# A change to a kernel

A Trainium2 kernel in raw Bass. Each change is traced through the code before it is run; then its result is given, and at the end why.

## The inputs

The reference program's inputs, by name, type and shape:

~~~text
x: float32 [32, 64, 256]
ctx_1024: float32 [32, 64, 128]
pos_1xS: int32 [1, 64]
mask_BxS2_bk0: bool [32, 64]
mask_BxS_ik0: int32 [32, 64]
L0_xattn_ln_q_g: float32 [256]
L0_xattn_ln_q_b: float32 [256]
L0_xattn_Wq: float32 [256, 1024]
L0_xattn_Wkv: float32 [128, 2048]
L0_xattn_Wo: float32 [1024, 256]
L0_xattn_attn_gate: float32 [1]
L0_xattn_ln_ff_g: float32 [256]
L0_xattn_ln_ff_b: float32 [256]
L0_xattn_W1: float32 [256, 1024]
L0_xattn_W2: float32 [1024, 256]
L0_xattn_ff_gate: float32 [1]
L1_xattn_W_mem: float32 [256, 128]
L1_xattn_W_gate: float32 [256, 512]
L1_xattn_b_gate: float32 [256]
L1_xattn_norm_w: float32 [256]
L2_xattn_ln_in_w: float32 [256]
L2_xattn_ln_post_attn_w: float32 [256]
L2_xattn_ln_post_cross_w: float32 [256]
L2_xattn_v_qkv: float32 [256, 768]
L2_xattn_l_qkv: float32 [256, 768]
L2_xattn_v_dense: float32 [256, 256]
L2_xattn_l_dense: float32 [256, 256]
L2_xattn_cq_w: float32 [256, 128]
L2_xattn_ckv_w: float32 [128, 256]
L2_xattn_cdense_w: float32 [128, 256]
L2_xattn_v_gate: float32 [256, 688]
L2_xattn_v_up: float32 [256, 688]
L2_xattn_v_down: float32 [688, 256]
L2_xattn_l_gate: float32 [256, 688]
L2_xattn_l_up: float32 [256, 688]
L2_xattn_l_down: float32 [688, 256]
L3_xattn_ln_q_g: float32 [256]
L3_xattn_ln_q_b: float32 [256]
L3_xattn_Wq: float32 [256, 1024]
L3_xattn_Wkv: float32 [128, 2048]
L3_xattn_Wo: float32 [1024, 256]
L3_xattn_attn_gate: float32 [1]
L3_xattn_ln_ff_g: float32 [256]
L3_xattn_ln_ff_b: float32 [256]
L3_xattn_W1: float32 [256, 1024]
L3_xattn_W2: float32 [1024, 256]
L3_xattn_ff_gate: float32 [1]
~~~

## The kernel

This version passes the check below. Parts that the changes do not touch are left out, as marked.

~~~python
from contextlib import ExitStack
import numpy as np
import concourse.bass as bass
from concourse import mybir
ALU = mybir.AluOpType
ACT = mybir.ActivationFunctionType
AX = mybir.AxisListType
F32 = mybir.dt.float32
F32R = mybir.dt.float32r
BF16 = mybir.dt.bfloat16
I32 = mybir.dt.int32
U8 = mybir.dt.uint8
P = 128
BATCH = 32
SEQ = 64
TOK = BATCH * SEQ
D = 256
DC = D // P
CTX = 128
TILES = TOK // P
SORTED = TILES + 1
BT = 2
BLK = BT * P
NB = TOK // BLK
BB = BLK // SEQ
HEADS = 16
PAIRS = HEADS // 2
# ... lines 28 to 56 left out
    def __init__(self, core, name, banks, jobs):
        self.banks = banks
        self.full = [core.sem(f"{name}_full{b}") for b in banks]
        self.empty = [core.sem(f"{name}_empty{b}") for b in banks]
        self.at, fills, drains = {}, [0] * len(banks), [0] * len(banks)
        for n, (job, d) in enumerate(jobs):
            b = n % len(banks)
            self.at[job] = (b, fills[b], drains[b], d)
            fills[b] += 1
            drains[b] += d
        self.fills, self.drains = fills, drains
    def bank(self, job):
        return self.banks[self.at[job][0]]
    def full_of(self, job):
        return self.full[self.at[job][0]]
    def empty_of(self, job):
        return self.empty[self.at[job][0]]
    def filled(self, job, t):
        b, fills, _, _ = self.at[job]
        return t * self.fills[b] + fills + 1
# ... lines 77 to 79 left out
    def drained(self, job, t):
        b, _, drains, d = self.at[job]
        return t * self.drains[b] + drains + d
# ... lines 83 to 89 left out
def f32(part):
    return part.bitcast(F32)
# ... lines 92 to 94 left out
class Core:
    def __init__(self, nc, ctx, dram, out):
        self.nc, self.ctx, self.dram, self.out = nc, ctx, dram, out
        def sb(name, shape, dt=F32):
            return ctx.enter_context(nc.sbuf_tensor(name, shape, dt))
# ... lines 100 to 111 left out
        self.vm = sb("vm", [P, TILES + BT])
        self.not_vm = sb("not_vm", [P, TILES + BT])
        self.rope = sb("rope", [P, 32])
        self.rank = sb("rank", [P, TILES], I32)
        self.pick = sb("pick", [P, SORTED], I32)
# ... lines 117 to 130 left out
        self.low = -(-nc.sbuf_base // 64) * 64
        self.high = nc.sbuf_top // 64 * 64
        self.psum = ctx.enter_context(nc.psum_tensor("psum", [P, 8, 512], F32))
# ... lines 134 to 145 left out
    def sem(self, name):
        self.phase_sems.append(self.nc.alloc_semaphore(name=name))
        return self.phase_sems[-1]
# ... lines 149 to 162 left out
        at = [self.low_end[n]]
        def place(name, shape, dt=F32):
            size = int(np.prod(shape[1:])) * (2 if dt == BF16 else 4)
            size = -(-size // 64) * 64
            t = self.nc.alloc_sbuf_tensor_at(f"p{n}_{name}", shape, dt, offset=at[0])
            at[0] += size
            assert at[0] <= self.high_start[n], (n, name, at[0], self.high_start[n])
            return t
# ... lines 171 to 175 left out
class NextWeights:
    def __init__(self, core, n):
        self.core, self.n = core, n
        if n < len(WEIGHTS):
            self.landed = core.sem(f"w{n}_landed")
            self.high_done = core.sem(f"w{n}_high_done")
            self.low_done = core.sem(f"w{n}_low_done")
# ... lines 183 to 189 left out
    def split(self, pool, t, ready):
        if self.n >= len(WEIGHTS):
            return
        c = CHUNK[self.n]
        h, l = self.core.weights[self.n]
        at = bass.ds(t * c, c)
        raw = self.core.w_raw[:, 0:c]
        pool.wait_ge(self.landed, 16 * t + 16)
        pool.wait_ge(ready, 1)
        pool.tensor_copy(h[:, at], raw).then_inc(self.high_done, 1)
        pool.wait_ge(self.high_done, t + 1)
        pool.tensor_tensor(l[:, at], raw, f32(h[:, at]), ALU.subtract).then_inc(self.low_done, 1)
class Norm:
    def __init__(self, core, n, kind, eps, xn, ring, last_job, ready=None):
        self.core, self.kind, self.eps, self.xn, self.ring, self.last = core, kind, eps, xn, ring, last_job
        self.stats_done = core.sem(f"n{n}_stats")
        self.mean_done = core.sem(f"n{n}_mean")
        self.var_done = core.sem(f"n{n}_var")
        self.rstd_done = core.sem(f"n{n}_rstd")
        self.xn_done = core.sem(f"n{n}_xn")
        self.steps = 1 if kind == "layer" else 3
        self.outs = 2 * BT if kind == "experts" else BT
    def stats(self, dve, t, src=None):
        c = self.core
        for k in range(BT):
            row = c.x[:, bass.ds(t * BT + k, 1), :].squeeze(1) if src is None else src[:, k, :]
# ... lines 216 to 236 left out
    def normalise(self, dve, t):
# ... lines 238 to 241 left out
        for k in range(BT):
            row = c.x[:, bass.ds(t * BT + k, 1), :].squeeze(1)
# ... lines 244 to 252 left out
    def scale_rows(self, act, t):
# ... lines 254 to 257 left out
        for k in range(BT):
            row = c.x[:, bass.ds(t * BT + k, 1), :].squeeze(1)
            act.activation(self.xn[:, k, 0, :], row, ACT.Copy, scale=c.rstd[:, k:k + 1]).then_inc(self.xn_done, 1)
class Turned:
    def __init__(self, core, n, norm, ring, jobs, y, xh, xl, gain, shift):
        self.core, self.norm, self.ring, self.jobs = core, norm, ring, jobs
        self.y, self.xh, self.xl, self.gain, self.shift = y, xh, xl, gain, shift
        self.high_done = core.sem(f"t{n}_high")
        self.split_done = core.sem(f"t{n}_split")
# ... lines 267 to 269 left out
        for j, job in enumerate(self.jobs):
# ... lines 271 to 280 left out
        for j, job in enumerate(self.jobs):
# ... lines 282 to 290 left out
    def high(self, act, t):
        n = len(self.jobs)
        for j, job in enumerate(self.jobs):
            part = slice(j * DC, (j + 1) * DC)
            act.wait_ge(self.ring.empty_of(job), self.ring.drained(job, t))
            act.activation(self.xh[:, part, :], self.y[:, part, :], ACT.Copy).then_inc(self.high_done, 1)
    def low(self, eng, t):
        n = len(self.jobs)
        for j, job in enumerate(self.jobs):
            part = slice(j * DC, (j + 1) * DC)
            eng.wait_ge(self.high_done, n * t + j + 1)
            eng.tensor_tensor(self.xl[:, part, :], self.y[:, part, :], f32(self.xh[:, part, :]), ALU.subtract)\
               .then_inc(self.split_done, 1)
    def split(self, dve, t):
        n = len(self.jobs)
        for j, job in enumerate(self.jobs):
            part = slice(j * DC, (j + 1) * DC)
            dve.wait_ge(self.ring.empty_of(job), self.ring.drained(job, t))
            dve.tensor_copy(self.xh[:, part, :], self.y[:, part, :]).then_inc(self.high_done, 1)
            dve.wait_ge(self.high_done, n * t + j + 1)
            dve.tensor_tensor(self.xl[:, part, :], self.y[:, part, :], f32(self.xh[:, part, :]), ALU.subtract)\
               .then_inc(self.split_done, 1)
# ... lines 313 to 315 left out
        for j, job in enumerate(self.jobs):
# ... lines 317 to 325 left out
        for j, job in enumerate(self.jobs):
# ... lines 327 to 340 left out
def keep_clock(pe, core, bank, n):
    for _ in range(n):
        pe.matmul(core.psum[:, bank, :], core.ident_b[:, :], wide(core.causal[:, :], 1, 8), start=True, stop=True)
class Softmax:
    def __init__(self, core, n, place, ring, read_job, banks=(0, 2)):
        self.core, self.ring, self.read_job, self.banks = core, ring, read_job, banks
        self.e = place("e", [P, BT, HEADS, SEQ])
        self.top = place("top", [P, BT, HEADS])
        self.total = place("total", [P, BT, HEADS])
        self.inverse = place("inverse", [P, BT, HEADS])
        self.scored = core.sem(f"s{n}_scored")
        self.top_done = core.sem(f"s{n}_top")
        self.less_done = core.sem(f"s{n}_less")
        self.exp_done = core.sem(f"s{n}_exp")
        self.total_done = core.sem(f"s{n}_total")
        self.inverse_done = core.sem(f"s{n}_inverse")
        self.ready = core.sem(f"s{n}_ready")
    def scores(self, k):
        at = self.banks[k]
        return self.core.psum[:, at:at + 2, :].rearrange("p b (h j) -> p (b h) j", j=SEQ)
    def less_top(self, dve, t, k):
        dve.wait_ge(self.scored, BT * t + k + 1)
        dve.tensor_reduce(self.top[:, k, :], self.scores(k), AX.X, ALU.max).then_inc(self.top_done, 1)
        dve.wait_ge(self.top_done, BT * t + k + 1)
        if not first(t):
            job = self.read_job[k]
            dve.wait_ge(self.ring.full_of(job), self.ring.filled(job, t - 1))
        dve.tensor_tensor(self.e[:, k], self.scores(k), wide(self.top[:, k, :], 2, SEQ), ALU.subtract)\
           .then_inc(self.less_done, 1)
    def exp(self, act, t, k):
        act.wait_ge(self.less_done, BT * t + k + 1)
        act.activation(self.e[:, k], self.e[:, k], ACT.Exp).then_inc(self.exp_done, 1)
    def sums(self, dve, t, k):
        dve.wait_ge(self.exp_done, BT * t + k + 1)
        dve.tensor_reduce(self.total[:, k, :], self.e[:, k], AX.X, ALU.add).then_inc(self.total_done, 1)
        dve.wait_ge(self.total_done, BT * t + k + 1)
        dve.reciprocal(self.inverse[:, k, :], self.total[:, k, :]).then_inc(self.inverse_done, 1)
    def divide(self, pool, t, k):
# ... lines 379 to 384 stand in the diff
        job = f"pt{k}{i}"
# ... lines 386 to 393 left out
        job = f"pt{k}{i}"
# ... lines 395 to 397 left out
def output_high(act, core, ring, job, dst, src, done, t):
    act.wait_ge(ring.full_of(job), ring.filled(job, t))
    act.activation(dst, src, ACT.Copy).then_inc(done, 1)
def output_low(dve, core, ring, job, dst, src, high, done, count, t):
    dve.wait_ge(done, count)
    dve.tensor_tensor(dst, src, f32(high), ALU.subtract).then_inc(ring.empty_of(job), 1)
# ... lines 404 to 406 left out
    for dst, src in zip(buf, (core.ctx_h, core.ctx_l)):
        dve.tensor_scalar(dst[:, :], f32(src[:, block_tokens(t)]), 1.0, None, ALU.mult).then_inc(sem, 1)
def setup(core):
    nc, dram = core.nc, core.dram
    place = core.placer(0)
    raw_ctx = place("raw_ctx", [P, TILES, CTX])
    mask8 = place("mask8", [P, TILES, SEQ // 4], I32)
    maskf = place("maskf", [P, TILES, SEQ])
    half_f = place("half_f", [P, P])
    types = place("types", [P, 2, TILES], I32)
    typef = place("typef", [P, 2, TILES])
# ... lines 418 to 429 stand in the diff
        return tables_sb[0:rows, a - KEPT:a - KEPT + n]
    loaded, tables, landed = core.sem("loaded"), core.sem("tables"), [core.sem(f"w0_landed{c}") for c in range(4)]
# ... lines 432 to 440 stand in the diff
    per = TILES // GROUPS
# ... lines 442 to 444 left out
    with nc.Block() as block:
# ... lines 446 to 457 left out
        def _(pool):
            pool.memset(mask8[:, :, :], 0).then_inc(blank, 1)
            pool.memset(half_f[:, :], 0.0).then_inc(blank, 1)
            pool.memset(core.x[:, TILES:TILES + BT, :], 0.0).then_inc(core.begun, 1)
            pool.memset(core.spare[:, :], 0.0).then_inc(zeroed, 1)
# ... lines 463 to 474 stand in the diff
            pool.tensor_tensor(core.hm4[:, :], core.col("hm8")[:, 0:4], core.col("hm8")[:, 4:8], ALU.add).then_inc(zeroed, 1)
            pool.tensor_tensor(core.hm8[:, :], core.col("hm16")[:, 0:8], core.col("hm16")[:, 8:16], ALU.add).then_inc(zeroed, 1)
            pool.tensor_copy(core.half_sel[:, :], half_f[:, :]).then_inc(zeroed, 1)
            pool.tensor_copy(maskf[:, :, :], mask8[:, :, :].bitcast(U8)).then_inc(mask_done, 1)
            pool.wait_ge(mask_done, 1)
            pool.memset(core.mask_row[:, TILES:TILES + BT, :], 0.0).then_inc(mask_done, 1)
            pool.tensor_scalar(core.mask_row[:, 0:TILES, :], maskf[:, :, :], -1.0, -MASKED, ALU.add, ALU.mult).then_inc(mask_done, 1)
# ... lines 482 to 484 left out
        def _(pe):
            pe.wait_ge(loaded, 16)
            pe.wait_ge(tables, 16 * 8)
            for g in range(GROUPS):
                for i in range(per):
                    done = pe.transpose(core.psum[:, g, i * P:(i + 1) * P], raw_ctx[:, g * per + i, :], core.col("ident"))
# ... lines 491 to 506 stand in the diff
            at, _ = COLS["batch_sel"]
            for rows in (slice(0, 2), slice(SEQ, SEQ + 2)):
# ... lines 509 to 522 left out
        def _(dve):
            n = 0
            def chained(ins):
                nonlocal n
                n += 1
                ins.then_inc(steps, 1)
                dve.wait_ge(steps, n)
            dve.wait_ge(tables, 16 * 8)
            chained(dve.tensor_copy(posf[:, 0, :], pos[:, :]))
            chained(dve.tensor_scalar(posf[:, 1, :], posf[:, 0, :], 0.0, float(SEQ), ALU.is_lt, ALU.mult))
            chained(dve.tensor_tensor(posf[:, 2, :], posf[:, 1, :], posf[:, 0, :], ALU.add))
            chained(dve.tensor_scalar(posf[:, 0, :], posf[:, 2, :], 0.0, float(SEQ - 1), ALU.max, ALU.min))
            dve.tensor_scalar(onehot[:, :], posf[:, 0, :], table("tcol", SEQ), None, ALU.is_equal).then_inc(rope_done, 1)
# ... lines 536 to 565 stand in the diff
                dve.tensor_tensor(l[:, part], raw_w[:, part], f32(h[:, part]), ALU.subtract).then_inc(kept, 1)
def gated_attention(core, n, gate):
    nc, psum = core.nc, core.psum
    place = core.placer(n)
# ... lines 570 to 580 left out
    pt = place("pt", [P, BT, PAIRS, P])
    oh = place("oh", [P, PAIRS, BLK], F32R)
    ol = place("ol", [P, PAIRS, BLK], F32R)
    ring_x = Ring(core, f"x{n}", (2,), [("xt", 1)])
# ... lines 585 to 588 left out
    ring2 = Ring(core, f"o{n}", (6, 7),
                 [(f"{w}{k}{i}", 1) for k in range(BT) for w in ("pt", "av") for i in range(2)])
# ... lines 591 to 594 left out
    turned = Turned(core, n, norm, ring_x, ["xt"], y, xh, xl, f"g{n}", f"b{n}")
    soft = Softmax(core, n, place, ring2, ["pt01", "pt11"], (0, 0))
    following = NextWeights(core, n + 1)
    copied, out_high, started, masked, passed, wo_high, wo_split, placed, cleared, gathered = (
        core.sem(f"{s}{n}") for s in ("copied", "out_high", "started", "masked", "passed", "wo_high", "wo_split", "placed", "cleared",
                                      "gathered"))
# ... lines 601 to 914 left out
    nc, psum = core.nc, core.psum
    place = core.placer(n)
# ... lines 917 to 924 left out
    ring = Ring(core, f"f{n}", tuple(range(6)), [("xt", 1)] + [(f"h{i}", 1) for i in range(4)] + [("w2", 1)])
# ... lines 926 to 928 left out
    turned = Turned(core, n, norm, ring, ["xt"], y, xh, xl, f"g{n}", f"b{n}")
    following = NextWeights(core, n + 1)
# ... lines 931 to 1037 left out
    nc, psum = core.nc, core.psum
    place = core.placer(n)
# ... lines 1040 to 1048 left out
    pt = place("pt", [P, BT, P])
# ... lines 1050 to 1052 left out
    ring2 = Ring(core, "m2_", (4, 5, 6, 7), [("pt", 1), ("ct", 1), ("cx", 1), ("gt", 1)])
# ... lines 1054 to 1056 left out
    following = NextWeights(core, n + 1)
    sems = ("copied", "rows_ready", "x_high", "x_split", "top_done", "exp_done", "total_done", "inverse_done", "prob_ready",
            "ct_high", "fused_done", "zeroed")
    (copied, rows_ready, x_high, x_split, top_done, exp_done, total_done, inverse_done, prob_ready,
     ct_high, fused_done, zeroed) = (core.sem(f"m_{s}") for s in sems)
# ... lines 1062 to 1128 left out
                    done = pe.transpose(psum[:, ring2.bank("pt"), tile(k)], prob[:, k, :, :], core.col("ident"))
# ... lines 1130 to 1288 left out
def add_experts(dve, core, ring, jobs, mixed, t):
    for k, job in enumerate(jobs):
        row = core.x[:, bass.ds(BT * t + k, 1), :].squeeze(1)
# ... lines 1292 to 1294 left out
    for k, job in enumerate(jobs):
        row = core.x[:, bass.ds(BT * t + k, 1), :].squeeze(1)
# ... lines 1297 to 1301 left out
def self_attention(core, n):
    nc, psum = core.nc, core.psum
    place = core.placer(n)
    XC = 2 * DC
    HD = D // HEADS
# ... lines 1307 to 1312 left out
    pt = place("pt", [P, BT, PAIRS, P])
    oh, ol = (place(s, [P, DC, BLK], F32R) for s in ("oh", "ol"))
    ring_x = Ring(core, "sx_", (0, 1), [("xv", 1), ("xo", 1)])
    ring1 = Ring(core, "s1_", (4, 5), [("qk0", 1), ("qk1", 1), ("rt0", 2), ("v0", 2), ("rt1", 2), ("v1", 2)])
    ring2 = Ring(core, "s2_", (6, 7),
                 [("pt00", 1), ("pt01", 1), ("av0", 1), ("pt10", 1), ("pt11", 1), ("av1", 1), ("d0", 1), ("d1", 1)])
# ... lines 1319 to 1321 left out
    turned = Halved(core, n, norm, ring_x, ["xv", "xo"], None, xh, xl, f"g{n}", None)
    soft = Softmax(core, n, place, ring2, ["pt01", "pt11"])
    following = NextWeights(core, n + 1)
# ... lines 1325 to 1330 stand in the diff
            sweep(sp, lambda: following.load(sp, 0), lambda u: following.load(sp, u), lambda: None)
        @block.gpsimd
        def _(pool):
            def rotate(t):
                for k in range(BT):
                    pool.wait_ge(ring1.empty_of(f"qk{k}"), ring1.drained(f"qk{k}", t))
                    pool.tensor_tensor(turned_qk[:, k, :], by_cos[:, k, :], by_sin[:, k, :], ALU.add).then_inc(rotated, 1)
            def late(t):
                rotate(t)
                norm.invert(pool, t + 1)
# ... lines 1341 to 1349 stand in the diff
        def _(pe):
# ... lines 1351 to 1406 left out
            def project_out(t, k):
                job = f"d{k}"
                pe.wait_ge(ring2.empty_of(f"av{k}"), ring2.drained(f"av{k}", t))
# ... lines 1410 to 1414 left out
            def turn_rows(t):
# ... lines 1416 to 1421 stand in the diff
                keep_clock(pe, core, 7, 3)
                for k in range(BT):
                    project_qk(0, k)
                keep_clock(pe, core, 7, 6)
                turn_qk(0, 0)
                project_values(0, 0)
                turn_qk(0, 1)
                score(0, 0)
                project_values(0, 1)
# ... lines 1431 to 1437 stand in the diff
                project_qk(u, 1)
# ... lines 1439 to 1448 left out
                for k in range(BT):
# ... lines 1450 to 1456 stand in the diff
                for k in range(BT):
# ... lines 1458 to 1513 left out
        def _(dve):
# ... lines 1515 to 1520 left out
            def rotate(t, k):
# ... lines 1522 to 1531 left out
                dve.tensor_tensor(sin[:, :, half:HD], src[:, :, 0:half], wide(core.rope[:, HD + half:2 * HD], 1, heads), ALU.mult)\
                   .then_inc(ring1.empty_of(job), 1)
            def outputs(t, k):
# ... lines 1535 to 1540 stand in the diff
                turned.low_of_bank(dve, 0)
                for k in range(BT):
                    rotate(0, k)
                norm.stats(dve, 1)
                norm.normalise(dve, 1)
                dve.wait_ge(cleared, 1)
                keep_values(copy, 1, 0, 0)
                soft.less_top(dve, 0, 0)
                keep_values(copy, 1, 0, 1)
                soft.less_top(dve, 0, 1)
# ... lines 1551 to 1556 stand in the diff
                outputs(u - 1, 0)
                rotate(u, 1)
# ... lines 1559 to 1565 left out
                soft.sums(dve, u, 0)
# ... lines 1567 to 1572 stand in the diff
            sweep(dve, head, step, tail)
def cross_attention(core, n):
    nc, psum = core.nc, core.psum
    place = core.placer(n)
    HD = P // HEADS
# ... lines 1578 to 1586 left out
    pt = place("pt", [P, BT, PAIRS, P])
    oh, ol = (place(s, [P, BLK], F32R) for s in ("oh", "ol"))
    ring_x = Ring(core, "cx_", (4,), [("xt", 1)])
    ring1 = Ring(core, "c1_", (5,), [("q", 1), ("v0", 2), ("v1", 2)])
    ring_k = Ring(core, "ck_", (4, 5), [("k0", 1), ("k1", 1)])
    ring2 = Ring(core, "c2_", (6, 7),
                 [("pt00", 1), ("pt01", 1), ("pt10", 1), ("pt11", 1), ("av0", 1), ("av1", 1), ("cd", 1)])
    cq = [w.rearrange("p (c m) -> p c m", c=DC) for w in core.weight(n, "cq")]
# ... lines 1595 to 1603 stand in the diff
        def _(sp):
            sweep(sp, lambda: following.load(sp, 0), lambda u: following.load(sp, u), lambda: None)
        @block.gpsimd
        def _(pool):
            def bring_context(t):
                if not first(t):
                    pool.wait_ge(ring1.full_of("v1"), ring1.filled("v1", t - 1))
                for dst, src in zip((ch_b, cl_b), (core.ctx_h, core.ctx_l)):
                    pool.tensor_copy(dst[:, :], f32(src[:, block_tokens(t)])).then_inc(copied, 1)
            def scatter(t):
                pool.wait_ge(ring2.empty_of("cd"), ring2.drained("cd", t))
# ... lines 1615 to 1636 stand in the diff
            def project_keys(t):
                for job, before, last in (("k0", ring_x, "xt"), ("k1", ring1, "v1")):
                    if not first(t):
                        pe.wait_ge(before.empty_of(last), before.drained(last, t if job == "k0" else t - 1))
# ... lines 1641 to 1669 left out
            def weigh(t, k):
                job = f"av{k}"
                for i in range(2):
# ... lines 1673 to 1688 stand in the diff
                done.then_inc(ring2.full_of("cd"), 1)
            def turn_rows(t):
                if first(t):
                    pe.wait_ge(ring_k.empty_of("k0"), ring_k.drained("k0", 0))
                else:
                    pe.wait_ge(ring_k.empty_of("k0"), ring_k.drained("k0", t - 1))
                turned.transpose(pe, t)
            def head():
# ... lines 1697 to 1707 left out
                keep_clock(pe, core, 7, 6)
# ... lines 1709 to 1723 stand in the diff
                weigh(u - 1, 1)
                project_values(u, 1)
                project_keys(u + 1)
# ... lines 1727 to 1733 stand in the diff
                    weigh(NB - 1, k)
                project_out(NB - 1)
            sweep(pe, head, step, tail)
        def keep_values(copy, b, t, k):
            job = f"v{k}"
            src = psum[64 * b:64 * b + 64, ring1.bank(job), 0:P].rearrange("p (a e s d) -> p a e s d", a=4, e=2, s=2)
            for s in range(2):
                dst = vals[64 * s:64 * s + 64, 2 * k + b, :, :].rearrange("p a (e w) -> p a e w", e=2)
                copy(job, ring1.filled(job, t) if s == 0 else None, dst[:, :, :, s * HD:(s + 1) * HD], src[:, :, :, s, :], s == 1)
        @block.scalar
        def _(act):
# ... lines 1745 to 1754 left out
            def spread_keys(t):
                act.wait_ge(ring_k.full_of("k0"), ring_k.filled("k0", t))
                src = psum[:, ring_k.bank("k0"), 0:BLK].rearrange("p (b j) -> p b j", b=BB)
                for h in range(SHARE):
# ... lines 1759 to 1765 stand in the diff
                turned.scale(act, 0)
                turned.high(act, 0)
                keep_queries(0)
                norm.scale_rows(act, 1)
                act.wait_ge(cleared, 1)
                keep_values(copy, 0, 0, 0)
                soft.exp(act, 0, 0)
                turned.scale(act, 1)
# ... lines 1774 to 1782 stand in the diff
                soft.exp(act, u, 0)
                keep_output(u - 1, 0)
                keep_values(copy, 0, u, 0)
                turned.scale(act, u + 1)
# ... lines 1787 to 1795 stand in the diff
                    keep_output(NB - 1, k)
            sweep(act, head, step, tail)
        @block.vector
        def _(dve):
# ... lines 1800 to 1805 left out
            def spread_keys(t):
                dve.wait_ge(ring_k.full_of("k1"), ring_k.filled("k1", t))
                src = psum[:, ring_k.bank("k1"), 0:BLK].rearrange("p (b j) -> p b j", b=BB)
# ... lines 1809 to 1816 stand in the diff
                dve.tensor_tensor(rows, psum[:, ring2.bank("cd"), :].rearrange("p (k d) -> p k d", k=BT), rows, ALU.add)\
                   .then_inc(ring2.empty_of("cd"), 1)
            def head():
                norm.stats(dve, 0)
                spread_keys(0)
                turned.low(dve, 0)
                norm.stats(dve, 1)
                dve.wait_ge(cleared, 1)
# ... lines 1825 to 1847 stand in the diff
                    outputs(NB - 1, k)
                residual(NB - 1)
            sweep(dve, head, step, tail)
def experts(core, n):
    nc, psum = core.nc, core.psum
    place = core.placer(n)
# ... lines 1854 to 1862 left out
    ring_x = Ring(core, "ex_", (0,), [("xt", 1)])
# ... lines 1864 to 1866 left out
    turned = Turned(core, n, norm, ring_x, ["xt"], None, xh, xl, f"g{n}", None)
    following = NextWeights(core, n + 1)
# ... lines 1869 to 1997 left out
                    done = dve.scalar_tensor_tensor(xl[:, t % 2, c, :], psum[:, ring_x.bank("xt"), c * BLK:(c + 1) * BLK],
                                                    core.col(f"g{n}")[:, c:c + 1], f32(xh[:, t % 2, c, :]), ALU.mult, ALU.subtract)
# ... lines 2000 to 2033 left out
        core = Core(nc, ctx, dram, out)
# ... lines 2035 to 2052 left out
def _pack(a):
# ... lines 2054 to 2078 left out
        at, n = COLS[name]
# ... lines 2080 to 2094 left out
    inv = (1.0 / 10000.0 ** (np.arange(0, 16, 2, dtype=np.float32) / 16)).astype(np.float32)
    ang = np.outer(np.arange(SEQ, dtype=np.float32), inv).astype(np.float32)
    at, _ = COLS["cossin"]
# ... lines 2098 to 2104 left out
    after = np.concatenate([types[:, 1:], np.zeros((BATCH, 1), types.dtype)], 1)
# ... lines 2106 to 2110 left out
def kernel(**inputs):
# ... lines 2112 to 2115 left out
    dram = {k: nc.dram_tensor(f"in_{k}", v.shape, mybir.dt.from_np(v.dtype), kind="ExternalInput").ap() for k, v in packed.items()}
# ... lines 2117 to 2120 left out
~~~

## The check

Each version is built for the chip and then run in the instruction-level simulator with its race detector on. The run must end, and the outputs must be finite and agree with the reference within bounds. A version can fail by a data race, a semaphore race, a deadlock, NaN or inf, wrong values, a read of memory that it has not written, or a refusal by the build. The simulator fills memory that was never written with NaN and refuses most reads of bytes that still belong to an earlier tile. The race detector takes semaphore waits and drains, with what follows from them, as order. Queue order serves between TensorE's matmuls and transposes, except in the row-tile case below; on another engine it does not order a compute instruction's write after an earlier compute instruction's read, whatever the distance. It also counts as data races, when nothing orders them, two engines on one PSUM bank and 32-partition quadrant, reads included; two matmuls from different row tiles of one tiling mode into one bank and quadrant; and two Pool instructions in which different Q7 cores both read or both write the same 16 partitions, the cores being counted from each operand's start partition. A wait on an engine's compute instruction covers its earlier compute instructions. Most reads of SBUF or PSUM bytes last written under another tensor's name are refused, padding included.

## Change 1, to the kernel above

~~~diff
--- before.py
+++ after.py
@@ -379,6 +379,31 @@
         pool.wait_ge(self.inverse_done, BT * t + k + 1)
         pool.tensor_tensor(self.e[:, k], self.e[:, k], wide(self.inverse[:, k, :], 2, SEQ), ALU.mult)\
             .then_inc(self.ready, 1)
+class Undivided(Softmax):
+    def __init__(self, core, n, place, ring, read_job, head_cols, banks=(0, 2)):
+        super().__init__(core, n, place, ring, read_job, banks)
+        self.inv, self.out = (place(s, [P, BT, head_cols]) for s in ("inv", "out"))
+        self.ready = self.exp_done
+        self.inv_done = core.sem(f"s{n}_inv")
+        self.out_high = core.sem(f"s{n}_out_high")
+        self.out_low = core.sem(f"s{n}_out_low")
+    def divide_output(self, dve, t, k, job, n):
+        at = self.core.psum[:, self.ring.bank(job), :]
+        dve.wait_ge(self.ring.full_of(job), self.ring.filled(job, t))
+        dve.wait_ge(self.out_low, BT * t + k + 1)
+        dve.reciprocal(self.inv[:, k, :], at[:, n:2 * n]).then_inc(self.inv_done, 1)
+        dve.wait_ge(self.inv_done, BT * t + k + 1)
+        dve.tensor_tensor(self.out[:, k, :], at[:, 0:n], self.inv[:, k, :], ALU.mult).then_inc(self.ring.empty_of(job), 1)
+    def high(self, act, t, k, job, dst):
+        act.wait_ge(self.ring.empty_of(job), self.ring.drained(job, t))
+        act.activation(dst, self.out[:, k, :], ACT.Copy).then_inc(self.out_high, 1)
+    def begin(self, pool):
+        pool.sem_inc(self.out_low, BT)
+    def low_ready(self, t, k):
+        return BT + BT * t + k + 1
+    def low(self, pool, t, k, dst, high):
+        pool.wait_ge(self.out_high, BT * t + k + 1)
+        pool.tensor_tensor(dst, self.out[:, k, :], f32(high), ALU.subtract).then_inc(self.out_low, 1)
 def turn_probabilities(pe, core, soft, ring, t, k):
     pe.wait_ge(soft.ready, BT * t + k + 1)
     for i in range(2):
@@ -418,12 +443,6 @@
     pos = place("pos", [SEQ, P], I32)
     posf = place("posf", [SEQ, 3, P])
     onehot = place("onehot", [SEQ, P])
-    row_i = place("row_i", [P, P], I32)
-    row, later, ones, is_v, is_o = (place(s, [P, P]) for s in ("row", "later", "ones", "is_v", "is_o"))
-    totals = place("totals", [P, 2, P])
-    thr, sel = (place(s, [P, SORTED]) for s in ("thr", "sel"))
-    count, base, base_rows = (place(s, [P, 1]) for s in ("count", "base", "base_rows"))
-    rank_v, rank_o = (place(s, [P, TILES]) for s in ("rank_v", "rank_o"))
     tables_sb = place("tables", [P, NCOLS - KEPT])
     def table(name, rows=P):
         a, n = COLS[name]
@@ -432,9 +451,8 @@
     x_landed = core.sem("x_landed")
     turned, kept = core.sem("ctx_turned"), core.sem("ctx_kept")
     w_high, ctx_high, steps, rope_done = core.sem("w0_high"), core.sem("ctx_high"), core.sem("setup_steps"), core.sem("rope_done")
-    tanh_done, zeroed = core.sem("tanh_done"), core.sem("pad_zeroed")
+    tanh_done, zeroed, sel_done = core.sem("tanh_done"), core.sem("pad_zeroed"), core.sem("sel_done")
     mask_done, pool_low, blank = core.sem("mask_done"), core.sem("w0_pool_low"), core.sem("blank")
-    rows_made, types_set, summed, total_kept, ranked = (core.sem(s) for s in ("rows_made", "types_set", "summed", "total_kept", "ranked"))
     n_chunks = len(landed)
     wc = (WCOLS[0] - W_ATT["wo"]) // n_chunks
     GROUPS = 4
@@ -463,12 +481,6 @@
             pool.memset(f32(core.ctx_pad), 0.0).then_inc(zeroed, 1)
             pool.memset(core.vm[:, TILES:TILES + BT], 0.0).then_inc(zeroed, 1)
             pool.memset(core.not_vm[:, TILES:TILES + BT], 0.0).then_inc(zeroed, 1)
-            pool.iota(row_i[:, :], [[1, P]], base=0, channel_multiplier=0).then_inc(rows_made, 1)
-            pool.memset(ones[:, :], 1.0).then_inc(rows_made, 1)
-            pool.memset(is_v[:, :], 0.0).then_inc(rows_made, 1)
-            pool.memset(is_o[:, :], 0.0).then_inc(rows_made, 1)
-            pool.wait_ge(rows_made, 4)
-            pool.tensor_copy(row[:, :], row_i[:, :]).then_inc(rows_made, 1)
             pool.wait_ge(tables, 16 * 8)
             pool.tensor_copy(core.ident_b[:, :], core.col("ident")).then_inc(zeroed, 1)
             pool.tensor_copy(core.causal[:, :], table("causal")).then_inc(zeroed, 1)
@@ -491,16 +503,6 @@
                 done.then_inc(turned, 1)
             pe.wait_ge(rope_done, 1)
             pe.matmul(core.psum[:, 4, 0:32], onehot[:, :], table("cossin", SEQ), start=True, stop=True).then_inc(turned, 1)
-            pe.wait_ge(types_set, 4)
-            for i, kind in enumerate((is_v, is_o)):
-                done = pe.matmul(core.psum[:, 5, i * P:(i + 1) * P], kind[:, :], ones[:, :], start=True, stop=True)
-            done.then_inc(summed, 1)
-            pe.wait_ge(total_kept, 1)
-            for i, kind in enumerate((is_v, is_o)):
-                at = slice(i * TILES, (i + 1) * TILES)
-                pe.matmul(core.psum[:, 6, at], later[:, :], kind[:, 0:TILES], start=True, stop=False)
-                pe.matmul(core.psum[:, 6, at], totals[:, i, :], later[:, 0:TILES], start=False, stop=True)
-            pe.matmul(core.psum[:, 6, 2 * TILES:2 * TILES + 1], totals[:, 0, :], ones[:, 0:1], start=True, stop=True).then_inc(summed, 1)
         @block.scalar
         def _(act):
             act.wait_ge(blank, 2)
@@ -536,30 +538,13 @@
             chained(dve.tensor_copy(typef[:, :, :], types[:, :, :]))
             chained(dve.tensor_scalar(typef[:, :, :], typef[:, :, :], 1.0, None, ALU.is_equal))
             chained(dve.tensor_tensor(core.vm[:, 0:TILES], typef[:, 0, :], typef[:, 1, :], ALU.mult))
-            chained(dve.tensor_scalar(core.not_vm[:, 0:TILES], core.vm[:, 0:TILES], -1.0, 1.0, ALU.mult, ALU.add))
-            dve.wait_ge(rows_made, 5)
-            dve.tensor_copy(is_v[:, 0:TILES], core.vm[:, 0:TILES]).then_inc(types_set, 1)
-            dve.tensor_copy(is_o[:, 0:TILES], core.not_vm[:, 0:TILES]).then_inc(types_set, 1)
-            dve.tensor_scalar(later[:, :], row[:, :], table("tcol"), None, ALU.is_gt).then_inc(types_set, 1)
-            dve.tensor_scalar(thr[:, :], row[:, 0:SORTED], float(P), None, ALU.mult).then_inc(types_set, 1)
+            dve.tensor_scalar(core.not_vm[:, 0:TILES], core.vm[:, 0:TILES], -1.0, 1.0, ALU.mult, ALU.add).then_inc(sel_done, 1)
             for g in range(GROUPS):
                 part = slice(g * per * P, (g + 1) * per * P)
                 dve.wait_ge(ctx_high, g + 1)
                 dve.tensor_tensor(core.ctx_l[:, part], core.psum[:, g, :], f32(core.ctx_h[:, part]), ALU.subtract).then_inc(kept, 1)
             dve.wait_ge(turned, GROUPS + 1)
             dve.tensor_copy(core.rope[:, :], core.psum[:, 4, 0:32]).then_inc(kept, 1)
-            dve.wait_ge(summed, 1)
-            dve.tensor_copy(totals[:, :, :], core.psum[:, 5, 0:2 * P]).then_inc(total_kept, 1)
-            dve.wait_ge(summed, 2)
-            chained(dve.tensor_copy(count[:, :], core.psum[:, 6, 2 * TILES:2 * TILES + 1]))
-            chained(dve.tensor_scalar(sel[:, :], thr[:, :], count[:, 0:1], None, ALU.is_lt))
-            dve.tensor_scalar(core.pick[:, :], sel[:, :], -1.0, 1.0, ALU.mult, ALU.add).then_inc(ranked, 1)
-            chained(dve.tensor_reduce(base[:, :], sel[:, :], AX.X, ALU.add))
-            chained(dve.tensor_scalar(base_rows[:, :], base[:, :], float(P), None, ALU.mult))
-            chained(dve.tensor_tensor(rank_v[:, :], core.psum[:, 6, 0:TILES], core.vm[:, 0:TILES], ALU.mult))
-            chained(dve.scalar_tensor_tensor(rank_o[:, :], core.psum[:, 6, TILES:2 * TILES], base_rows[:, 0:1], core.not_vm[:, 0:TILES],
-                                             ALU.add, ALU.mult))
-            dve.tensor_tensor(core.rank[:, :], rank_v[:, :], rank_o[:, :], ALU.add).then_inc(ranked, 1)
             for c in range(1, n_chunks):
                 part = slice(c * wc, (c + 1) * wc)
                 dve.wait_ge(w_high, c + 1)
@@ -1325,6 +1310,13 @@
     probs = lambda c, s: 4 * (s // 2) + 2 * c + s % 2
     rotated, out_high, cleared, mixed, passed = (core.sem(f"{s}{n}") for s in ("rotated", "out_high", "cleared", "mixed", "passed"))
     tile = lambda k: slice(k * P, (k + 1) * P)
+    row_i, at_i = place("row_i", [P, P], I32), place("at_i", [P, 1], I32)
+    row, later, ones, is_v, is_o = (place(s, [P, P]) for s in ("row", "later", "ones", "is_v", "is_o"))
+    at_f, count, base, base_rows = (place(s, [P, 1]) for s in ("at_f", "count", "base", "base_rows"))
+    totals = place("totals", [P, 2, P])
+    thr, sel = (place(s, [P, SORTED]) for s in ("thr", "sel"))
+    rank_v, rank_o = (place(s, [P, TILES]) for s in ("rank_v", "rank_o"))
+    rows_made, types_set, summed, total_kept, ranked = (core.sem(s) for s in ("rows_made", "types_set", "summed", "total_kept", "ranked"))
     with nc.Block() as block:
         @block.sync
         def _(sp):
@@ -1341,9 +1333,23 @@
                 following.split(pool, t, cleared)
                 soft.divide(pool, t, 0)
                 soft.divide(pool, t, 1)
+            def set_types():
+                pool.iota(row_i[:, :], [[1, P]], base=0, channel_multiplier=0).then_inc(rows_made, 1)
+                pool.iota(at_i[:, :], [[0, 1]], base=0, channel_multiplier=1).then_inc(rows_made, 1)
+                pool.memset(is_v[:, :], 0.0).then_inc(rows_made, 1)
+                pool.memset(is_o[:, :], 0.0).then_inc(rows_made, 1)
+                pool.memset(ones[:, :], 1.0).then_inc(types_set, 1)
+                pool.wait_ge(rows_made, 4)
+                pool.tensor_copy(row[:, :], row_i[:, :]).then_inc(rows_made, 1)
+                pool.tensor_copy(at_f[:, :], at_i[:, :]).then_inc(rows_made, 1)
+                pool.tensor_copy(is_v[:, 0:TILES], core.vm[:, 0:TILES]).then_inc(types_set, 1)
+                pool.tensor_copy(is_o[:, 0:TILES], core.not_vm[:, 0:TILES]).then_inc(types_set, 1)
+                pool.wait_ge(rows_made, 6)
+                pool.tensor_scalar(thr[:, :], row[:, 0:SORTED], float(P), None, ALU.mult).then_inc(types_set, 1)
             def head():
                 norm.invert(pool, 0)
                 pool.memset(vals[:, :, :, :, :], 0.0).then_inc(cleared, 1)
+                set_types()
                 late(0)
             sweep(pool, head, late, lambda: None)
         @block.tensor
@@ -1416,6 +1422,18 @@
                 if not first(t):
                     pe.wait_ge(soft.less_done, BT * t - BT + 1)
                 turned.transpose(pe, t)
+            def sum_types():
+                pe.wait_ge(types_set, 4)
+                for i, kind in enumerate((is_v, is_o)):
+                    done = pe.matmul(psum[:, 7, i * P:(i + 1) * P], kind[:, :], ones[:, :], start=True, stop=True)
+                done.then_inc(summed, 1)
+            def rank_types():
+                pe.wait_ge(total_kept, 2)
+                for i, kind in enumerate((is_v, is_o)):
+                    at = slice(i * TILES, (i + 1) * TILES)
+                    pe.matmul(psum[:, 3, at], later[:, :], kind[:, 0:TILES], start=True, stop=False)
+                    pe.matmul(psum[:, 3, at], totals[:, i, :], later[:, 0:TILES], start=False, stop=True)
+                pe.matmul(psum[:, 3, 2 * TILES:2 * TILES + 1], totals[:, 0, :], ones[:, 0:1], start=True, stop=True).then_inc(summed, 1)
             def head():
                 keep_clock(pe, core, 7, 12)
                 turn_rows(0)
@@ -1431,7 +1449,7 @@
                 score(0, 1)
                 keep_clock(pe, core, 7, 6)
                 turn_rows(1)
-                keep_clock(pe, core, 7, 6)
+                sum_types()
             def step(u):
                 project_qk(u, 0)
                 turn_probabilities(pe, core, soft, ring2, u - 1, 0)
@@ -1450,7 +1468,8 @@
                     project_out(u - 1, k)
             def tail():
                 pe.wait_ge(soft.less_done, BT * NB)
-                keep_clock(pe, core, 3, 14)
+                rank_types()
+                keep_clock(pe, core, 2, 10)
                 for k in range(BT):
                     turn_probabilities(pe, core, soft, ring2, NB - 1, k)
                     weigh(NB - 1, k)
@@ -1535,6 +1554,23 @@
                 output_low(dve, core, ring2, f"av{k}", ol[:, :, tile(k)],
                            psum[:, ring2.bank(f"av{k}"), 0:D].rearrange("p (c t) -> p c t", c=DC), oh[:, :, tile(k)], out_high,
                            BT * t + k + 1, t)
+            def rank_rows():
+                dve.wait_ge(summed, 2)
+                dve.wait_ge(types_set, 4)
+                dve.tensor_copy(count[:, :], psum[:, 3, 2 * TILES:2 * TILES + 1]).then_inc(ranked, 1)
+                dve.tensor_tensor(rank_v[:, :], psum[:, 3, 0:TILES], core.vm[:, 0:TILES], ALU.mult).then_inc(ranked, 1)
+                dve.wait_ge(ranked, 2)
+                dve.tensor_scalar(sel[:, :], thr[:, :], count[:, 0:1], None, ALU.is_lt).then_inc(ranked, 1)
+                dve.wait_ge(ranked, 3)
+                dve.tensor_scalar(core.pick[:, :], sel[:, :], -1.0, 1.0, ALU.mult, ALU.add).then_inc(ranked, 1)
+                dve.tensor_reduce(base[:, :], sel[:, :], AX.X, ALU.add).then_inc(ranked, 1)
+                dve.wait_ge(ranked, 5)
+                dve.tensor_scalar(base_rows[:, :], base[:, :], float(P), None, ALU.mult).then_inc(ranked, 1)
+                dve.wait_ge(ranked, 6)
+                dve.scalar_tensor_tensor(rank_o[:, :], psum[:, 3, TILES:2 * TILES], base_rows[:, 0:1], core.not_vm[:, 0:TILES],
+                                         ALU.add, ALU.mult).then_inc(ranked, 1)
+                dve.wait_ge(ranked, 7)
+                dve.tensor_tensor(core.rank[:, :], rank_v[:, :], rank_o[:, :], ALU.add).then_inc(ranked, 1)
             def head():
                 norm.stats(dve, 0)
                 norm.normalise(dve, 0)
@@ -1551,6 +1587,10 @@
                 turned.low_of_bank(dve, 1)
                 for k in range(BT):
                     soft.sums(dve, 0, k)
+                dve.wait_ge(summed, 1)
+                dve.tensor_copy(totals[:, :, :], psum[:, 7, 0:2 * P]).then_inc(total_kept, 1)
+                dve.wait_ge(rows_made, 6)
+                dve.tensor_scalar(later[:, :], row[:, :], at_f[:, 0:1], None, ALU.is_gt).then_inc(total_kept, 1)
             def step(u):
                 rotate(u, 0)
                 norm.stats(dve, u + 1)
@@ -1567,6 +1607,7 @@
                 add_experts(dve, core, ring2, ("d0", "d1"), mixed, u - 1)
                 soft.sums(dve, u, 1)
             def tail():
+                rank_rows()
                 for k in range(BT):
                     outputs(NB - 1, k)
                 add_experts(dve, core, ring2, ("d0", "d1"), mixed, NB - 1)
@@ -1595,9 +1636,10 @@
     ckv, cd = core.weight(n, "ckv"), core.weight(n, "cd")
     norm = Norm(core, n, "rms", "eps6", xn, ring_x, "xt")
     turned = Turned(core, n, norm, ring_x, ["xt"], y, xh, xl, f"g{n}", None)
-    soft = Softmax(core, n, place, ring2, ["pt01", "pt11"])
+    soft = Undivided(core, n, place, ring2, ["pt01", "pt11"], P)
+    per_head = place("per_head", [P, 2, 2, 2, HD])
     following = NextWeights(core, n + 1)
-    copied, out_high, cleared, passed = (core.sem(f"{s}{n}") for s in ("copied", "out_high", "cleared", "passed"))
+    copied, cleared, passed, selected = (core.sem(f"{s}{n}") for s in ("copied", "cleared", "passed", "selected"))
     tile = lambda k: slice(k * P, (k + 1) * P)
     with nc.Block() as block:
         @block.sync
@@ -1615,22 +1657,34 @@
                 for i in range(BT * t, BT * t + BT):
                     pool.indirect_dma_start(core.sorted_in[:, :], bass.IndirectOffsetOnAxis(ap=core.rank[:, i:i + 1], axis=0),
                                             core.x[:, i, :], None).then_inc(core.scattered, 16)
+            def low_outputs(t):
+                for k in range(BT):
+                    soft.low(pool, t, k, ol[:, tile(k)], oh[:, tile(k)])
             def late(t):
                 bring_context(t)
                 norm.invert(pool, t + 1)
-                following.split(pool, t, cleared)
+                if t:
+                    low_outputs(t - 1)
+                turned.low(pool, t + 1)
                 if t >= 2:
                     scatter(t - 2)
-                soft.divide(pool, t, 0)
-                soft.divide(pool, t, 1)
+                following.split(pool, t, cleared)
             def head():
                 norm.invert(pool, 0)
                 pool.memset(vals[:, :, :, :], 0.0).then_inc(cleared, 1)
+                pool.memset(per_head[:, :, :, :, :], 0.0).then_inc(selected, 1)
+                soft.begin(pool)
+                pool.wait_ge(selected, 1)
+                for e in range(2):
+                    for s in range(2):
+                        pool.memset(per_head[64 * s:64 * s + 64, e, e, s, :], 1.0).then_inc(selected, 1)
+                pool.wait_ge(selected, 5)
                 late(0)
             head()
             for t in range(1, NB):
                 late(t)
             scatter(NB - 2)
+            low_outputs(NB - 1)
             scatter(NB - 1)
         @block.tensor
         def _(pe):
@@ -1673,16 +1727,20 @@
                     pe.wait_ge(ring2.empty_of(f"pt{k}{i}"), ring2.drained(f"pt{k}{i}", t))
                 pe.wait_ge(ring1.empty_of(f"v{k}"), ring1.drained(f"v{k}", t))
                 pe_wait_free(pe, ring2, job, t)
+                pe.wait_ge(selected, 5)
                 for b in range(2):
                     for e in range(2):
                         for s in range(4):
                             done = pe.matmul(psum[32 * s:32 * s + 32, ring2.bank(job), b * SEQ:(b + 1) * SEQ],
                                              vals[:, 2 * k + b, s, 32 * e:32 * e + 32], pt[:, k, 2 * s + e, b * SEQ:(b + 1) * SEQ],
                                              start=e == 0, stop=e == 1)
+                for e in range(2):
+                    for s in range(4):
+                        done = pe.matmul(psum[32 * s:32 * s + 32, ring2.bank(job), P:2 * P], per_head[:, e, :, :, :],
+                                         pt[:, k, 2 * s + e, :], start=e == 0, stop=e == 1)
                 done.then_inc(ring2.full_of(job), 1)
             def project_out(t):
-                for k in range(BT):
-                    pe.wait_ge(ring2.empty_of(f"av{k}"), ring2.drained(f"av{k}", t))
+                pe.wait_ge(soft.out_low, soft.low_ready(t, BT - 1))
                 pe_wait_free(pe, ring2, "cd", t)
                 for k in range(BT):
                     done = three(pe, psum[:, ring2.bank("cd"), k * D:(k + 1) * D], [o[:, tile(k)] for o in (oh, ol)], cd, True, True)
@@ -1709,15 +1767,15 @@
                 project_keys(1)
             def step(u):
                 pe.wait_ge(soft.less_done, BT * u - BT + 1)
-                keep_clock(pe, core, 0, 8)
+                keep_clock(pe, core, 0, 4)
                 project_queries(u)
-                keep_clock(pe, core, 1, 3)
+                keep_clock(pe, core, 1, 2)
                 score(u, 0)
                 turn_probabilities(pe, core, soft, ring2, u - 1, 0)
                 score(u, 1)
                 turn_probabilities(pe, core, soft, ring2, u - 1, 1)
                 pe.wait_ge(ring_k.empty_of("k0"), ring_k.drained("k0", u))
-                keep_clock(pe, core, ring_x.bank("xt"), 4)
+                keep_clock(pe, core, ring_x.bank("xt"), 2)
                 weigh(u - 1, 0)
                 project_values(u, 0)
                 turn_rows(u + 1)
@@ -1727,7 +1785,7 @@
                 project_out(u - 1)
             def tail():
                 pe.wait_ge(soft.less_done, BT * NB)
-                keep_clock(pe, core, 3, 8)
+                keep_clock(pe, core, 3, 2)
                 for k in range(BT):
                     turn_probabilities(pe, core, soft, ring2, NB - 1, k)
                 for k in range(BT):
@@ -1759,7 +1817,7 @@
                     done = act.activation(keys[:, :, h, :], src, ACT.Copy, scale=core.hm8[:, h:h + 1])
                 done.then_inc(ring_k.empty_of("k0"), 1)
             def keep_output(t, k):
-                output_high(act, core, ring2, f"av{k}", oh[:, tile(k)], psum[:, ring2.bank(f"av{k}"), 0:P], out_high, t)
+                soft.high(act, t, k, f"av{k}", oh[:, tile(k)])
             def head():
                 spread_keys(0)
                 norm.scale_rows(act, 0)
@@ -1774,9 +1832,9 @@
                 turned.high(act, 1)
                 keep_values(copy, 0, 0, 1)
                 spread_keys(1)
-                soft.exp(act, 0, 1)
             def step(u):
                 keep_queries(u)
+                soft.exp(act, u - 1, 1)
                 keep_probabilities(act, core, ring2, pt, u - 1, 0)
                 norm.scale_rows(act, u + 1)
                 keep_probabilities(act, core, ring2, pt, u - 1, 1)
@@ -1787,9 +1845,9 @@
                 turned.high(act, u + 1)
                 keep_output(u - 1, 1)
                 keep_values(copy, 0, u, 1)
-                soft.exp(act, u, 1)
                 spread_keys(u + 1)
             def tail():
+                soft.exp(act, NB - 1, 1)
                 for k in range(BT):
                     keep_probabilities(act, core, ring2, pt, NB - 1, k)
                 for k in range(BT):
@@ -1809,8 +1867,7 @@
                 dve.tensor_tensor(keys[:, :, SHARE:, :], wide(src, 2, SPREAD - SHARE), wide(wide(core.hm8[:, SHARE:], 2, SEQ), 1, BB),
                                   ALU.mult).then_inc(ring_k.empty_of("k1"), 1)
             def outputs(t, k):
-                output_low(dve, core, ring2, f"av{k}", ol[:, tile(k)], psum[:, ring2.bank(f"av{k}"), 0:P], oh[:, tile(k)], out_high,
-                           BT * t + k + 1, t)
+                soft.divide_output(dve, t, k, f"av{k}", P)
             def residual(t):
                 rows = core.x[:, block_tiles(t), :]
                 dve.wait_ge(ring2.full_of("cd"), ring2.filled("cd", t))
@@ -1825,23 +1882,17 @@
                 soft.less_top(dve, 0, 0)
                 soft.less_top(dve, 0, 1)
                 keep_values(copy, 1, 0, 0)
-                soft.sums(dve, 0, 0)
-                turned.low(dve, 1)
                 keep_values(copy, 1, 0, 1)
                 spread_keys(1)
-                soft.sums(dve, 0, 1)
             def step(u):
                 norm.stats(dve, u + 1)
                 soft.less_top(dve, u, 0)
                 soft.less_top(dve, u, 1)
                 outputs(u - 1, 0)
                 keep_values(copy, 1, u, 0)
-                soft.sums(dve, u, 0)
                 outputs(u - 1, 1)
                 keep_values(copy, 1, u, 1)
-                turned.low(dve, u + 1)
                 spread_keys(u + 1)
-                soft.sums(dve, u, 1)
                 residual(u - 1)
             def tail():
                 for k in range(BT):
~~~

### Trace

1. Hunks in order.
- `Undivided(Softmax)`: buffers inv, out; semaphores inv_done, out_high, out_low; `ready` becomes `exp_done`.
- Setup: ranking buffers, the five ranking semaphores, and the pool, PE and DVE ranking work (banks 5, 6) go; `not_vm` now increments `sel_done`.
- Self attention: ranking buffers and semaphores are placed there. Pool gets `set_types`. PE gets `sum_types` (bank 7, end of head, replacing a `keep_clock`) and `rank_types` (bank 3, tail; `keep_clock` moves to bank 2). DVE gets the totals copy and `later` at the end of head, and `rank_rows` at the start of tail.
- Cross attention: `Undivided`, `per_head`, `selected`; pool takes `turned.low(t+1)` and `low_outputs`; `weigh` adds denominators in columns P:2P; `exp(·,1)` moves one step later; DVE drops `sums` and `turned.low`; fewer `keep_clock`s.

2. Setup. Does any remaining wait name a removed semaphore? The removed waits go with the removed increments: types_set, summed, total_kept, ranked, rows_made. `sel_done` has no printed waiter; the read of `not_vm` comes in a later block. Block ends are not printed. Nothing printed is left waiting here.

3. `set_types`. rows_made counts row_i, at_i, is_v and is_o to 4, then row and at_f to 6. types_set counts ones, is_v, is_o and thr to 4. The copy into `is_v[:, 0:TILES]` follows `pool.wait_ge(rows_made, 4)`, so its memset is done. `thr` reads row after `wait_ge(rows_made, 6)`. All operands start at partition 0, so each Q7 core keeps its own 16 partitions. `later` on DVE waits for rows_made 6. These all close.

4. `rank_types` and `rank_rows`. Bank 3 belongs to the k=1 scores (banks 2 and 3). The PE writes it after `pe.wait_ge(soft.less_done, BT * NB)`, when DVE's last read of the scores is done. The two accumulation groups run one after the other, so the second `start=True` clears only bits of a finished group, which by the Trainium skill's page on PSUM leaves data intact. The PE then goes to bank 2 and ring2. DVE reads bank 3 after `summed` 2, and each chained step has its wait on `ranked` (2, 3, 5, 6, 7). Each operation has one PSUM tensor input. No fault here.

5. `sum_types`, bank 7. After `turn_rows(1)` the PE waits for types_set 4 and writes `psum[:, 7, 0:256]`, then summed = 1. At the end of its head DVE does `dve.wait_ge(summed, 1)` and `dve.tensor_copy(totals[:, :, :], psum[:, 7, 0:2 * P]).then_inc(total_kept, 1)`. Earlier use of bank 7 was `keep_clock`, PE only, so the write itself is safe.

6. Who writes bank 7 next, and does it wait for that copy? ring2 `s2_` has banks (6, 7): pt00→6, pt01→7, av0→6, pt10→7, pt11→6, av1→7, d0→6, d1→7. The first ring2 write to bank 7 is pt01 at t=0, in PE `step(1)`: `project_qk(1, 0)` then `turn_probabilities(..., 0, 0)`. That waits `soft.ready` ≥ 1. The ring cannot help: pt01 is first on its bank, with zero fills and zero drains before it, and `sum_types` is not a ring job.

7. Does `ready` ≥ 1 imply the totals copy? Ready 1 comes from Pool `divide(0, 0)`, which waits inverse_done 1, incremented by DVE `sums(0, 0)`. The DVE order is `sums(0, 0)`, `sums(0, 1)`, then the totals copy. A wait on `sums(0, 0)` covers only earlier DVE instructions. Pool can start divide(0, 0) while DVE still waits for exp_done 2 in `sums(0, 1)`.

8. Could `project_qk(1, 0)` bring the order? It is on ring1, bank 4, whose earlier jobs qk0, rt0, rt1 are all drained before `score(0, 1)` can have its inputs. Its x operands for t=1 come from `turned.low_of_bank(dve, 1)`, ahead of the sums on DVE. Its lines are not printed, but they are unchanged, and `total_kept` was not in this phase before. The only printed PE wait on `total_kept` is in `rank_types`, in the tail. So nothing orders the PE's pt01 transposes into bank 7 after DVE's read of bank 7: same bank, all quadrants. The Trainium skill's page on PSUM says the hardware does not arbitrate this; it raises a collision and may return wrong data. The totals could be overwritten too. This is an unordered pair whatever the timing.

9. Cross attention: `out_low`. `pool.sem_inc(out_low, 2)` gives 2; divide_output(0, 0) and (0, 1) wait 1 and 2; at t=1 the waits are 3 and 4, met by low(0, 0) and low(0, 1). `low_ready(t, 1)` = 2t+4 equals the count after low(t, 1). Reuse of inv and out follows through out_low → out_high → empty_of. Closed.

10. `per_head` and `weigh`. Head columns are 16e+8s+d, the layout `keep_values` implies; the memsets on partitions 64 to 127 start at Pool core 0, but `wait_ge(selected, 1)` before and `wait_ge(selected, 5)` after separate them from full-width work. The denominators' `start=True` clears bits only, after the value columns are finished; e=1 then adds to e=0.

11. `turned.low` split between DVE (t=0) and Pool (t≥1). Could Pool's increment of split_done stand in for DVE's? low(1) waits high_done 2; Act's `high(1)` comes after `keep_queries(0)`, which needs the t=0 queries and hence low(0). Ordered.

12. Deadlock in cross attention, step u. Act's `exp(u-1, 1)` follows `keep_queries(u)`, whose PE work precedes turn_probabilities(u-1, 1). Pool's low_outputs(u-1) needs Act's keep_output(u-1, 1), which needs high(u+1) but not Pool's low(u+1). project_out(u-1) is last in the PE step. No cycle shows.

13. Space. Cross attention grows by about 2.3 KB per partition, self attention by about 5 KB; the totals cannot be formed from the printed lines.

14. Weighing. The bank 7 conflict in self attention (DVE totals copy against the PE's pt01 transposes) exists on every schedule in the order sense and comes before cross attention. Space is a lesser, unseen risk. The forecast is a data race on PSUM bank 7.

Verdict before the run: it fails with a data race (chance of passing: 9 in 100).

### Result

The version failed with a data race.

~~~text
PsumBankConflict: PSUM bank conflict (core 0): PE WRITE(psum) and the earlier DVE READ(psum) both use PSUM bank 7, partitions 0-31, and nothing orders them: the earlier instruction is DVE instruction #517 and engine PE is only synchronized with DVE instructions through #514.
Prior Instruction I-3397 : DVE TensorCopy wait:S[summed]>=1 out=[dt.float32@p3_totals_2587_set:[[256, 128], [1, 256]]] in=[dt.float32@psum_set+3584:[[4096, 128], [1, 256]]]  update:S[total_kept]++1
Current Instruction I-2901 :  PE Matmult wait:S[s2__empty7]>=R[PE_tmp_2893] out=[dt.float32@psum_set+3584:[[4096, 128], [1, 128]]] in=[dt.float32@cols_set+568:[[696, 128], [1, 128]], dt.float32@p3_e_2572_set+512:[[2048, 128], [1, 128]]] start_tensor_calc=True stop_tensor_calc=True is_transpose=True tile_size=(128, 128) tile_position=(0, 0) 
~~~

## Trying a fix

Steps 6 to 8 found this. DVE #517 is the copy into `totals`; `soft.ready` covers DVE only through #514, the reciprocal of `sums(0, 0)`. Moving the copy before both `soft.sums` calls lets the existing inverse_done and ready waits carry its order to the pt01 transpose.

~~~diff
--- before.py
+++ after.py
@@ -1586,8 +1586,8 @@
                 soft.less_top(dve, 0, 1)
                 turned.low_of_bank(dve, 1)
-                for k in range(BT):
-                    soft.sums(dve, 0, k)
                 dve.wait_ge(summed, 1)
                 dve.tensor_copy(totals[:, :, :], psum[:, 7, 0:2 * P]).then_inc(total_kept, 1)
+                for k in range(BT):
+                    soft.sums(dve, 0, k)
                 dve.wait_ge(rows_made, 6)
                 dve.tensor_scalar(later[:, :], row[:, :], at_f[:, 0:1], None, ALU.is_gt).then_inc(total_kept, 1)
~~~

The copy now precedes the reciprocal that raises inverse_done to 1, so Pool's divide and the PE's wait for ready order the transpose after it. `sum_types` needs `turn_rows(1)` and Pool's head, neither of which needs the sums, so no deadlock is expected. `total_kept` still reaches 2. No space is added. The remaining risk is a second fault in the ranking tail or in cross attention that the race hid. Chance of passing: 76 in 100.

The patched version passed the check.

The run confirms that the copy's place behind the sums was the fault; the patched version was not run on a chip. The patch cures it: `ready` ≥ 1 now follows the copy through `inverse_done`. The first sums, and `divide(0, 0)` behind them, give up their overlap with `sum_types` and the copy. The forecast that `turn_rows(1)` needs no sums rests partly on left-out lines. The forecast was too wide on Pool's head: `sum_types`, with `turn_rows(1)` ahead of it, needs it only as far as `norm.invert(pool, 1)` in `late(0)`, while behind that `late(0)` holds the divides, which do need the sums. A PE wait for `total_kept` ≥ 1 ahead of the pt01 transpose would order the same pair without moving the copy; it was not run.

## Why change 1 failed

The rule comes from the check and from the Trainium skill's page on PSUM: two engines may not use one bank and quadrant without an order between them, reads included. In the passing kernel the printed head lines used bank 7 only for the PE's `keep_clock`, and the totals were read in setup from bank 5.

A chip could be harmed (not run): on overlap the page gives status 1004 and wrong reads, and a late copy would read transposed probabilities.

The trace in hindsight. Steps 6 and 7 decided the verdict and hold: pt01 is the first ring2 job on bank 7, and `ready` ≥ 1 covers `sums(0, 0)` but not the copy behind `sums(0, 1)`. Two phrases are loose: in cross attention DVE keeps `turned.low(dve, 0)`, against step 1 and as step 11 says; and five of the eight operations in `rank_rows` read no PSUM, so the one PSUM input of step 4 is the most that any has. Step 8 rested on left-out lines of `project_qk`, and steps 11 and 12 partly on left-out lines too; the message confirms step 8. The patched version passes with the cross attention code and the placements unchanged, so the check raises nothing on the doubts of steps 9 to 13, space included. Recounted, the growth is 2304 bytes in cross attention and 4800 in self attention, as step 13 roughly said. No second fault was named.

To carry over. When a one-off result is put in a PSUM bank that a ring also uses, check that the engine writing the ring's next job there waits, directly or through other engines, for the reader of the one-off result; a semaphore raised by an earlier instruction of that reader does not cover it.
